# A change to a kernel

A Trainium2 kernel in raw Bass. Each change is traced through the code before it is run; then its result is given, and at the end why.

## The inputs

From the reference program:

~~~python
kernel_name = 'mk_adaln_d1_jaxref_r4_1d2b17'
_drawn_inputs = setup_inputs
def setup_inputs(seed: int=0):
    np.random.seed(seed)
    _w = jnp.asarray
    def _L0_attn_setup():
        import jax, jax.numpy as jnp
        import numpy as np
        HIDDEN = 1024
        HEAD_DIM = 128
        N_Q_HEADS = 32
        N_KV_HEADS = 8
        SLIDING_WINDOW = 256
        ROPE_THETA = 10000.0
        BATCH, SEQ = (1, 512)
        def _rope(t, pos):
            d = t.shape[-1]
            half = d // 2
            inv_freq = ROPE_THETA ** (-jnp.arange(half, dtype=jnp.float32) / half)
            ang = pos[:, None].astype(jnp.float32) * inv_freq[None, :]
            cos = jnp.cos(ang)[None, :, None, :]
            sin = jnp.sin(ang)[None, :, None, :]
            t1, t2 = (t[..., :half], t[..., half:])
            return jnp.concatenate([t1 * cos - t2 * sin, t1 * sin + t2 * cos], axis=-1)
        key = jax.random.key(seed)
        ks = jax.random.split(key, 5)
        w_scale = HIDDEN ** (-0.5)
        return {'x': jax.random.normal(ks[0], (BATCH, SEQ, HIDDEN), jnp.float32), 'wq': jax.random.normal(ks[1], (HIDDEN, N_Q_HEADS * HEAD_DIM), jnp.float32) * w_scale, 'wk': jax.random.normal(ks[2], (HIDDEN, N_KV_HEADS * HEAD_DIM), jnp.float32) * w_scale, 'wv': jax.random.normal(ks[3], (HIDDEN, N_KV_HEADS * HEAD_DIM), jnp.float32) * w_scale, 'wo': jax.random.normal(ks[4], (N_Q_HEADS * HEAD_DIM, HIDDEN), jnp.float32) * w_scale}
    _L0_attn_in = _L0_attn_setup()
    def _L0_ffn_setup():
        import jax, jax.numpy as jnp
        import numpy as np
        N_EXPERTS = 8
        TOP_K = 2
        D_MODEL = 1024
        RANK = 64
        key = jax.random.key(seed)
        k0, k1, k2, k3 = jax.random.split(key, 4)
        inputs = jax.random.normal(k0, (4, 512, D_MODEL), dtype=jnp.float32)
        gate_w = jax.random.normal(k1, (N_EXPERTS, D_MODEL), dtype=jnp.float32) * 0.02
        lora_A = jax.random.normal(k2, (N_EXPERTS, RANK, D_MODEL), dtype=jnp.float32) * 0.02
        lora_B = jax.random.normal(k3, (N_EXPERTS, D_MODEL, RANK), dtype=jnp.float32) * 0.02
        return {'inputs': inputs, 'gate_w': gate_w, 'lora_A': lora_A, 'lora_B': lora_B}
    _L0_ffn_in = _L0_ffn_setup()
    _L0_c = _w((lambda *s: np.random.randn(*s).astype(np.float32) * 0.05)(4, 1024))
    _L0_wmod = _w((lambda *s: np.random.randn(*s).astype(np.float32) * 0.05)(1024, 6 * 1024) * 1024 ** (-0.5))
    _d = {'L0_attn_x': _L0_attn_in['x'], 'L0_attn_wq': _L0_attn_in['wq'], 'L0_attn_wk': _L0_attn_in['wk'], 'L0_attn_wv': _L0_attn_in['wv'], 'L0_attn_wo': _L0_attn_in['wo'], 'L0_ffn_gate_w': _L0_ffn_in['gate_w'], 'L0_ffn_lora_A': _L0_ffn_in['lora_A'], 'L0_ffn_lora_B': _L0_ffn_in['lora_B'], 'L0_c': _L0_c, 'L0_wmod': _L0_wmod}
    _x0 = _d['L0_attn_x']
    _d['L0_attn_x'] = jax.random.normal(jax.random.fold_in(jax.random.key(seed), 1), (4, 512, 1024), dtype=_x0.dtype)
    del _x0
    return _d
def setup_inputs(seed=0):
    import zlib
    import numpy as np
    out = dict(_drawn_inputs(seed))
    spreads = {}
    factors = {'L0_ffn_gate_w': 3.524, 'L0_ffn_lora_A': 3.049, 'L0_ffn_lora_B': 3.055}
    for name, (base, spread) in spreads.items():
        noise = np.random.default_rng([zlib.crc32(name.encode()), seed]).standard_normal(out[name].shape)
        drawn = base * np.exp(spread * noise) if base else spread * noise
        out[name] = jnp.asarray(drawn.astype(out[name].dtype))
    for name, factor in factors.items():
        out[name] = (out[name] * factor).astype(out[name].dtype)
    return out
~~~

## The kernel

This version passes the check below. Parts that the changes do not touch are left out, as marked.

~~~python
from contextlib import ExitStack
import numpy as np
import concourse.bass as bass
from concourse import mybir
F32 = mybir.dt.float32
F32R = mybir.dt.float32r
U32 = mybir.dt.uint32
ALU = mybir.AluOpType
ACT = mybir.ActivationFunctionType
P = 128
BATCH, SEQ, D = 4, 512, 1024
HEADS, KV = 32, 8
GQ = HEADS // KV
# ... lines 14 to 50 left out
        "iota": np.tile(np.arange(E, dtype=np.float32), (P, 1)),
    }
def adaln_block(nc, x, wq, wk, wv, wo, gate_wT, lora_aT, lora_bT, c, wmod, cos, sin, mask, ident, iota, out):
    x_rows = x.rearrange("b s d -> (b s) d")
    out_rows = out.rearrange("b s d -> (b s) d")
    mod_d = nc.dram_tensor("mod_scratch", (6 * BATCH, D), F32, kind="Internal").ap()
    x1_d = nc.dram_tensor("x1_scratch", (BATCH * SEQ, D), F32, kind="Internal").ap()
    w_d = {kind: [nc.dram_tensor(f"w_{kind}_{z}_scratch", (KV * P, cols), F32, kind="Internal").ap() for z in ("hi", "lo")]
           for kind, cols in (("v", KT * HD), ("k", KT * HD), ("q", KT * GQ * HD), ("o", GQ * D))}
    hT_d = [nc.dram_tensor(f"hT_{z}_scratch", (BATCH * P, KT, SEQ), F32, kind="Internal").ap() for z in ("hi", "lo")]
    with ExitStack() as top:
        def sb(stack, name, shape, dt=F32):
            return stack.enter_context(nc.sbuf_tensor(name, shape, dt))
        def sem(name):
            return top.enter_context(nc.semaphore(name))
        bank = [top.enter_context(nc.psum_tensor(f"bank{i}", [P, 512], F32)) for i in range(8)]
        ident_t = sb(top, "ident_t", [P, P])
        modT = [sb(top, f"modT{l}", [P, BATCH, 2, KT]) for l in range(2)]
        cT = sb(top, "cT", [P, KT, 32])
        modcur = sb(top, "modcur", [P, 1, 2, KT])
        st2 = sb(top, "st2", [P, QT, 2, 6])
        mv2 = sb(top, "mv2", [P, BATCH, QT, 2])
        lnv2 = sb(top, "lnv2", [P, 6, BATCH * QT])
        mvb = sb(top, "mvb", [P, QT, 2])
        STATS2 = 4 * QT + 1
        s_id = sem("s_id")
        def plain(ins):
            return ins.wait_op(s_id, 16, "sem-ge")
        s_wm = [sem(f"s_wm{i}") for i in range(4)]
        s_c0 = sem("s_c0"); s_sig = sem("s_sig"); s_sil = sem("s_sil"); s_ct = sem("s_ct"); s_ctc = sem("s_ctc")
        s_mm0 = sem("s_mm0"); s_mr0 = sem("s_mr0"); s_mt0 = sem("s_mt0"); s_mod0 = sem("s_mod0")
        s_wp = [sem(f"s_wp{i}") for i in range(4)]
        s_mm1 = sem("s_mm1"); s_mr1 = sem("s_mr1"); s_mt1 = sem("s_mt1"); s_mod1 = sem("s_mod1")
        s_gt = sem("s_gt"); s_gs = sem("s_gs"); s_md = [sem("s_md0"), sem("s_md1")]
        LNB = [5, 6, 3, 4, 7]
        LATE = (2, 5, 3, 4)
        LATE_BANK = [7, 5, 5, 5]
# ... lines 88 to 93 stand in the diff
            eng.dma_start(acc[:, i % 4, :], late_source(i)).then_inc(s_wp[i % 4], 16)
        def p0_sp(eng):
            eng.dma_start(c_in[:], c.rearrange("b (k p) -> (b k) p", p=P)).then_inc(s_c0, 16)
            eng.dma_start(ident_t[:], ident).then_inc(s_id, 16)
            load_chunk(eng, 0, 5, 0)
            for k in range(KT):
                if k >= 4:
                    eng.wait_ge(s_mm0, k - 3)
                eng.dma_start(wm[k % 4][:], wmod[k * P:(k + 1) * P, 0:2 * D]).then_inc(s_wm[k % 4], 16)
                if k == 3:
                    for t, src in ((cos_t, cos), (sin_t, sin), (mask_t, mask)):
# ... lines 105 to 120 stand in the diff
            first_chunk(eng, False)
            act_ln_sqrt(eng, 0)
            for j in (0, 1, 2):
                act_chunk(eng, 0, j)
            eng.wait_ge(s_mm0, KT)
            eng.activation(swapped[0][:], bank[2][:], ACT.Copy).then_inc(s_mr0, 1)
            for k in range(KT):
                act_ln_chunk(eng, 0, k, LNB[k % 5])
                if k in (3, 5):
                    act_chunk(eng, 0, 3 if k == 3 else 4)
# ... lines 131 to 142 stand in the diff
                              row[32 * j:32 * j + BATCH, :]).then_inc(s_md[q], 16)
        def dve_late_gate(eng, q, row, mabs, msgn):
            raw = bank[LATE_BANK[q]][:, 0:256]
            eng.wait_ge(s_mm1, KT * (q + 1))
            v = 5 * q
            eng.tensor_scalar(mabs, raw, -1.0, None, ALU.mult).then_inc(s_gt, 1)
            eng.tensor_scalar(msgn, raw, 0.0, 2.0, ALU.is_ge, ALU.mult).then_inc(s_gt, 1)
            eng.wait_ge(s_gt, v + 2)
            eng.tensor_tensor(mabs, mabs, raw, ALU.max).then_inc(s_gt, 1)
            eng.tensor_scalar(msgn, msgn, -1.0, None, ALU.add).then_inc(s_gt, 1)
            eng.wait_ge(s_gt, v + 4)
            eng.tensor_scalar(mabs, mabs, 0.25, None, ALU.max).then_inc(s_gt, 1)
            eng.wait_ge(s_gt, v + 5)
            eng.tensor_tensor(row, msgn, mabs, ALU.mult).then_inc(s_gs, 1)
        def dve_late_columns(eng, q):
            s = LATE[q] % 3
            eng.wait_ge(s_mt1, q - 1)
            src = bank[6][:, 0:256].rearrange("p (c j q) -> p j c q", c=2, j=4)
            for j in range(4):
                dst = modT[1][:, :, s, 2 * j:2 * j + 2].rearrange("p b c -> p c b")
                eng.tensor_scalar(dst, src[:, j, :, 0:BATCH], float(s), None, ALU.add).then_inc(s_mod1, 1)
        def p0_dve(eng):
            eng.memset(cT[:], 0.0).then_inc(s_sil, 1)
            eng.wait_ge(s_sig, 1)
            eng.tensor_scalar(c_sig[:], c_sig[:], 1.0, None, ALU.add).then_inc(s_sil, 1)
            eng.wait_ge(s_sil, 2)
            eng.reciprocal(c_sig[:], c_sig[:]).then_inc(s_sil, 1)
            eng.wait_ge(s_sil, 3)
            eng.tensor_tensor(c_in[:], c_in[:], c_sig[:], ALU.mult).then_inc(s_sil, 1)
            eng.wait_ge(s_ct, 1)
            eng.tensor_copy(cT[:, :, 0:BATCH], bank[1][:, 0:KT * BATCH].rearrange("p (b k) -> p k b", b=BATCH)).then_inc(s_ctc, 1)
            dve_ln_stats(eng, 0, 1, lambda t: None)
            dve_ln_normalise(eng, 0)
            eng.wait_ge(s_mt0, 1)
            src = bank[1][:].rearrange("p (c j q) -> p j c q", c=4, j=4)
            for s in range(2):
                for j in range(2):
                    dst = modT[0][:, :, s, 4 * j:4 * j + 4].rearrange("p b c -> p c b")
                    eng.tensor_scalar(dst, src[:, 2 * s + j, :, 0:BATCH], float(s), None, ALU.add).then_inc(s_mod0, 1)
            eng.wait_ge(s_mod0, 4)
            dve_ln_mod(eng, 0)
            for k in range(KT):
                dve_ln_chunk(eng, 0, k)
# ... lines 186 to 192 stand in the diff
                dve_mask(eng, 0, u)
            for u in range(EARLY):
                dve_recip(eng, 0, u)
            for u in range(EARLY):
                dve_normalise(eng, 0, u)
        def pe_slice(eng, i, rows):
            q, k = divmod(i, KT)
            for j in range(4):
                m = eng.matmul(bank[LATE_BANK[q]][32 * j:32 * j + 32, 0:256], cT[:, k, :], rows[:, j * 256:(j + 1) * 256],
                               start=k == 0, stop=k == KT - 1)
            m.then_inc(s_mm1, 1)
        def pe_gate_slice(eng, i):
            if i == 0:
                eng.wait_ge(s_h, KT)
            eng.wait_ge(s_wp[i % 4], 16 * (i // 4 + 1))
            pe_slice(eng, i, acc[:, i % 4, :])
        def pe_late_turn(eng, q, row):
            eng.wait_ge(s_mr1, q - 1)
            for cc in range(2):
                m = eng.transpose(bank[6][:, cc * P:(cc + 1) * P], row[:, cc * P:(cc + 1) * P], ident_t[:])
            m.then_inc(s_mt1, 1)
        def p0_pe(eng):
            eng.wait_ge(s_id, 16)
            eng.wait_ge(s_sil, 4)
            eng.transpose(bank[1][:, 0:KT * BATCH], c_in[:], ident_t[0:KT * BATCH, 0:KT * BATCH]).then_inc(s_ct, 1)
            eng.wait_ge(s_ctc, 1)
            for k in range(KT):
                eng.wait_ge(s_wm[k % 4], 16 * (k // 4 + 1))
                for j in range(4):
                    m = eng.matmul(bank[2][32 * j:32 * j + 32, :], cT[:, k, :], wm[k % 4][:, j * 512:(j + 1) * 512],
                                   start=k == 0, stop=k == KT - 1)
                m.then_inc(s_mm0, 1)
            for k in range(5):
                pe_ln_chunk(eng, 0, k, LNB[k], 5)
            eng.wait_ge(s_mr0, 1)
            for cc in range(4):
                m = eng.transpose(bank[1][:, cc * P:(cc + 1) * P], swapped[0][:, cc * P:(cc + 1) * P], ident_t[:])
            m.then_inc(s_mt0, 1)
            eng.wait_ge(s_mod0, 4)
            eng.wait_ge(s_split, 2)
            for k in range(KT):
                eng.wait_ge(s_h, k + 1)
                if k + 5 < KT:
                    pe_ln_chunk(eng, 0, k + 5, LNB[k], 5)
                if k % 2 == 0:
                    eng.wait_ge(s_split, 4 + k // 2)
                mk = mm3(eng, bank[0][:], sl(w_k, lambda t: t[:, k, :]), sl(hT, lambda t: t[:, k, :]), k == 0, k == KT - 1)
                if k == KT - 1:
# ... lines 241 to 251 stand in the diff
                pe_scores(eng, 0, u)
            pe_project(eng, 0, "V", w_v, slice(0, HD), 1, {})
        p1 = ExitStack()
        def sl(pair, f):
            return tuple(f(t) for t in pair)
        def split_pair(stack, name, shape):
            return sb(stack, name + "_hi", shape, F32R), sb(stack, name + "_lo", shape, F32R)
        with ExitStack() as a:
            wm = [sb(a, f"wm{i}", [P, 2 * D]) for i in range(4)]
        w_o = split_pair(p1, "w_o", [P, GQ, D])
        qo = split_pair(p1, "qo", [P, GQ, SEQ])
        kt_ = split_pair(p1, "kt_", [P, SEQ])
        v_ = split_pair(p1, "v_", [P, QT, HD])
        w_q = split_pair(p1, "w_q", [P, KT, GQ * HD])
        w_k = split_pair(p1, "w_k", [P, KT, HD])
        w_v = split_pair(p1, "w_v", [P, KT, HD])
        hT = split_pair(p1, "hT", [P, KT, SEQ])
        acc = sb(p1, "acc", [P, QT, D])
        stage = [sb(p1, f"stage{i}", [P, 1024]) for i in range(2)]
        swapped = [sb(p1, f"swapped{i}", [P, SEQ]) for i in range(2)]
        rotated = [sb(p1, f"rotated{i}", [P, SEQ]) for i in range(2)]
        with ExitStack() as a:
            c_in = sb(a, "c_in", [BATCH * KT, P])
            c_sig = sb(a, "c_sig", [BATCH * KT, P])
            mrow = sb(a, "mrow", [P, 256])
            mabs = sb(a, "mabs", [P, 256])
            msgn = sb(a, "msgn", [P, 256])
        prob = sb(p1, "prob", [P, GQ, 3 * P])
        cos_t = sb(p1, "cos_t", [P, SEQ])
        sin_t = sb(p1, "sin_t", [P, SEQ])
        mask_t = sb(p1, "mask_t", [P, 3 * P])
        nbias = sb(p1, "nbias", [P, UNITS])
        rowsum = sb(p1, "rowsum", [P, UNITS])
        rrow = sb(p1, "rrow", [P, UNITS])
        stats = sb(p1, "stats", [P, QT, 2, 6])
        mv = sb(p1, "mv", [P, QT, 2])
# ... lines 288 to 294 left out
        with ExitStack() as a:
            lx = sb(a, "lx", [P, D])
            lf = sb(a, "lf", [P, KT, P])
            l_hi, l_lo = split_pair(a, "l", [P, KT, P])
        p1.close()
        part_row, part_abs, part_sgn = (lf[:, 2 * i:2 * i + 2, :].rearrange("p k n -> p (k n)") for i in range(3))
        s_cst = sem("s_cst")
        s_stage = [sem("s_stage0"), sem("s_stage1")]
        s_split = sem("s_split")
        s_proj = sem("s_proj")
        s_wo = sem("s_wo")
        s_act = sem("s_act")
        s_dve = sem("s_dve")
        s_swp = sem("s_swp"); s_rs = sem("s_rs"); s_ra = sem("s_ra"); s_rh = sem("s_rh")
        s_qk = sem("s_qk")
        s_vt = sem("s_vt"); s_vh = sem("s_vh"); s_v = sem("s_v")
        s_S = sem("s_S"); s_msk = sem("s_msk"); s_exp = sem("s_exp"); s_rl = sem("s_rl"); s_nrm = [sem(f"s_nrm{h}") for h in range(GQ)]
        s_T = sem("s_T"); s_pth = sem("s_pth"); s_ptl = sem("s_ptl"); s_pv = sem("s_pv"); s_oh = sem("s_oh"); s_ol = sem("s_ol")
        s_xb = [sem(f"s_xb{t}") for t in range(QT)]
        s_ga = sem("s_ga"); s_x1 = sem("s_x1")
        s_ln = sem("s_ln"); s_sq = sem("s_sq"); s_xn = sem("s_xn"); s_lnT = sem("s_lnT"); s_lna = sem("s_lna"); s_lnh = sem("s_lnh"); s_h = sem("s_h")
        s_fin = sem("s_fin"); s_acc0 = sem("s_acc0"); s_mc1 = sem("s_mc1")
        LN_STEPS = 3 * QT + 8
        s_wor = sem("s_wor"); s_st2 = sem("s_st2")
        s_lx = sem("s_lx"); s_lst = sem("s_lst"); s_lsq = sem("s_lsq"); s_lxn = sem("s_lxn"); s_lt = sem("s_lt")
        s_laf = sem("s_laf"); s_lhi = sem("s_lhi"); s_llo = sem("s_llo"); s_hst = sem("s_hst"); s_hl = [sem(f"s_hl{i}") for i in range(KT // 2)]
        TILE_STEPS = 3 + 8
        s_ws = [sem(f"s_ws{j}") for j in range(NC)]
        s_dv = sem("s_dv"); s_dk = sem("s_dk"); s_do = sem("s_do"); s_vk = sem("s_vk"); s_lw = [sem("s_lw0"), sem("s_lw1")]; s_dq = [sem(f"s_dq{c}") for c in range(KT // 2)]
        def bank_free(eng, n, name):
            before = {"Q1": 1, "Q2": 2, "Q3": 3, "V": 4}
            if name in before:
                eng.wait_ge(s_rs, 5 * n + before[name])
        def chunk_source(j, g):
            if j == 0 or j == 5:
                w = wv if j == 0 else wk
                return w[:, bass.ds(g * HD, HD)].rearrange("(k p) n -> p k n", p=P), "p (k n) -> p k n", dict(n=HD)
            if j <= 4:
                k = 2 * (j - 1)
                return wq[k * P:(k + 2) * P, bass.ds(g * GQ * HD, GQ * HD)].rearrange("(k p) n -> p k n", p=P), "p (k n) -> p k n", dict(k=2)
            return wo[bass.ds(g * GQ * HD + (j - 6) * HD, HD), :], None, None
        def load_chunk(eng, slot, j, g):
            src, pat, kw = chunk_source(j, g)
            dst = stage[slot][:]
            if pat:
# ... lines 340 to 346 stand in the diff
                return (w_v if j == 0 else w_k)[z][:].bitcast(F32).rearrange("p k n -> p (k n)")
            if j <= 4:
                return w_q[z][:, 2 * (j - 1):2 * j, :].bitcast(F32).rearrange("p k n -> p (k n)")
            return w_o[z][:, j - 6, :].bitcast(F32)
        def kept(j, z, g):
            kind, c = ("v", 0) if j == 0 else ("k", 0) if j == 5 else ("q", j - 1) if j <= 4 else ("o", j - 6)
            return w_d[kind][z][bass.ds(g * P, P), c * 1024:(c + 1) * 1024]
        def sp_keep(eng, j, g):
            for z in range(2):
                eng.dma_start(kept(j, z, g), flat(j, z)).then_inc(s_ws[j], 16)
        def sp_fetch(eng, j, g, landed):
            for z in range(2):
                eng.dma_start(flat(j, z), kept(j, z, g)).then_inc(landed, 16)
        def sp_tile_load(eng, n, rows):
            eng.wait_ge(s_pv, QT * n)
            eng.dma_start(lx[:], rows).then_inc(s_lx, 16)
        def sp_tile_store(eng, b, t):
# ... lines 364 to 370 stand in the diff
            sp_fetch(eng, 0, n % KV, s_dv)
            eng.wait_ge(s_proj, 6 * n + 2)
            sp_fetch(eng, 5, (n + 1) % KV, s_dk)
            if before_o:
# ... lines 375 to 380 stand in the diff
                i = KT * q + k
                c = i - KT
                if c >= 2:
                    eng.wait_ge(s_mm1, i - 1)
                eng.dma_start(stage[c % 2][:], late_source(i)).then_inc(s_lw[c % 2], 16)
        def sp_reload(eng, b1):
            n = b1 * KV
            eng.wait_ge(s_vk, n - 1)
            eng.wait_ge(s_hst, 32 * QT * b1)
            for q in range(KT // 2):
                if q == KT // 4:
                    eng.wait_ge(s_proj, 6 * n + 1)
                for z in range(2):
                    eng.dma_start(hT[z][:, 2 * q:2 * q + 2, :].bitcast(F32), hT_d[z][bass.ds(b1 * P, P), 2 * q:2 * q + 2, :]).then_inc(s_hl[q], 16)
        def sp_groups(eng, b, rows, store):
            for t in range(QT):
                n = b * KV + 1 + t
                sp_direct_group(eng, n, lambda: sp_tile_load(eng, n, rows(t)))
                if store:
                    sp_tile_store(eng, b, t)
            if store:
                with eng.Fori(1 + QT, KV) as g:
                    sp_direct_group(eng, b * KV + g)
            else:
# ... lines 405 to 412 stand in the diff
            last = BATCH - 1
            for j in range(NC - 2):
                eng.wait_ge(s_split, j + 3)
                sp_keep(eng, j, 0 if j != 5 else 1)
            for t in range(QT):
                n = 1 + t
                for j in range(NC):
                    if j == 2:
                        sp_tile_load(eng, n, x_tile(0, t))
                    sp_chunk(eng, n, j)
                    jj, nn = (NC - 2 + j, n - 1) if j < 2 else (j - 2, n)
                    sp_keep(eng, jj, (nn + 1) % KV if jj == 5 else nn)
                sp_tile_store(eng, 0, t)
            with eng.Fori(1 + QT, KV) as n:
                for j in range(NC):
                    sp_chunk(eng, n, j)
                    jj, nn = (NC - 2 + j, n - 1) if j < 2 else (j - 2, n)
                    sp_keep(eng, jj, (nn + 1) % KV if jj == 5 else nn)
            for j in (NC - 2, NC - 1):
                eng.wait_ge(s_split, 10 * (KV - 1) + j + 3)
                sp_keep(eng, j, KV - 1)
            sp_reload(eng, 1)
            for j in range(NC):
                eng.wait_ge(s_ws[j], 32 * KV)
            sp_direct_group(eng, KV)
            with eng.Fori(1, last) as b:
                sp_groups(eng, b, lambda t: x_tile(b, t), True)
                sp_reload(eng, b + 1)
                sp_direct_group(eng, (b + 1) * KV)
            eng.wait_ge(s_x1, 16 * QT + 16)
            sp_groups(eng, last, lambda t: x1_d[t * P:(t + 1) * P, :], False)
        s_hi = sem("s_hi")
        def chunk(j):
            slot = (1 + j) % 2
            if j == 0:
                dst = sl(w_v, lambda w: w[:])
            elif j <= 4:
                dst = sl(w_q, lambda w: w[:, 2 * (j - 1):2 * j, :])
            elif j == 5:
                dst = sl(w_k, lambda w: w[:])
            else:
                dst = sl(w_o, lambda w: w[:, j - 6, :])
            src = stage[slot][:]
            if len(dst[0].shape) == 3:
                src = src.rearrange("p (k n) -> p k n", n=dst[0].shape[2])
            return slot, dst, src
        def act_chunk(eng, n, j):
            slot, dst, src = chunk(j)
            if j == 0:
                eng.wait_ge(s_proj, 6 * n + 1)
            elif j == 5:
                eng.wait_ge(s_proj, 6 * n + 2)
            elif j == 6:
                eng.wait_ge(s_wo, 8 * n + 1)
            if not (isinstance(n, int) and n == 0):
                eng.wait_ge(s_ws[j], 32 * n)
            eng.wait_ge(s_stage[slot], 16 * (5 * n + (1 + j) // 2 + 1))
            eng.activation(dst[0], src, ACT.Copy).then_inc(s_hi, 1)
        def pool_chunk(eng, n, j):
            slot, dst, src = chunk(j)
            eng.wait_ge(s_hi, 10 * n + j + 2)
            eng.tensor_tensor(dst[1], src, dst[0].bitcast(F32), ALU.subtract).then_inc(s_split, 1)
        def first_chunk(eng, pool):
            slot, dst, src = chunk(5)
            if pool:
                eng.wait_ge(s_hi, 1)
                eng.tensor_tensor(dst[1], src, dst[0].bitcast(F32), ALU.subtract).then_inc(s_split, 1)
# ... lines 480 to 488 stand in the diff
                pool_chunk(eng, 0, j)
            eng.wait_ge(s_mm1, KT)
            plain(eng.memset(acc[:], 0.0)).then_inc(s_acc0, 1)
# ... lines 492 to 499 stand in the diff
            with eng.Fori(1, BATCH) as b:
                eng.wait_ge(s_fin, 2 * QT * b)
                plain(eng.memset(acc[:], 0.0)).then_inc(s_acc0, 1)
        def mm3(eng, o, st, mv_, start, stop):
            eng.matmul(o, st[0], mv_[0], start=start, stop=False)
            eng.matmul(o, st[0], mv_[1], start=False, stop=False)
            return eng.matmul(o, st[1], mv_[0], start=False, stop=stop)
        def pe_project(eng, n, name, w, cols, bk, waits, between=lambda k: None):
            bank_free(eng, n, name)
            for k in range(KT):
                if k in waits:
                    eng.wait_ge(*waits[k])
                m = mm3(eng, bank[bk][:], sl(w, lambda t: t[:, k, cols]), sl(hT, lambda t: t[:, k, :]), k == 0, k == KT - 1)
                if k == KT - 1:
                    m.then_inc(s_proj, 1)
                between(k)
        SBANK = [bank[2], bank[3], bank[4]]
        def pe_tile(eng, n, i):
            eng.wait_ge(s_lxn, i + 1)
            eng.wait_ge(s_ptl, UNITS * (n + 1))
            for k in range(KT):
                m = eng.transpose(bank[5 + k // 4][:, (k % 4) * P:(k % 4 + 1) * P], lx[:, k * P:(k + 1) * P], ident_t[:])
            m.then_inc(s_lt, 1)
        def wo_bank(half, fill):
            return bank[1] if fill and half < FILL else SBANK[half % 3]
        def pe_wo(eng, n, half, fill, direct):
            t, c = divmod(half, 2)
            if half == 0:
                if direct:
                    eng.wait_ge(s_do, 128 * (n - (KV - 1)))
                else:
                    eng.wait_ge(s_split, 10 * n + 12)
            if c == 0:
                eng.wait_ge(s_ol, QT * n + t + 1)
            if fill and 1 <= half < FILL:
                eng.wait_ge(s_wor, 8 * n + half + 1)
# ... lines 536 to 573 left out
        def pe_attention(eng, n, k_at, fill, k_direct, b1=None, o_direct=True):
            for u in range(UNITS):
# ... lines 576 to 583 left out
                if u in k_at:
                    k = k_at.index(u)
                    if k == 0:
                        if k_direct:
                            eng.wait_ge(s_dk, 32 * (n - (KV - 1)))
                        else:
                            eng.wait_ge(s_split, 10 * n + 8)
# ... lines 591 to 608 left out
        def pe_qv(eng, n, direct, tile=None, part=None):
            for h in range(GQ):
                def between(k):
                    if part is not None and h < 3 and k % 4 == 3:
                        pe_part_slice(eng, KT * part + 2 + 2 * h + k // 4)
                    if part in (2, 3) and h == 3 and k == 5:
                        pe_late_turn(eng, part, part_row)
# ... lines 616 to 618 left out
                if h == 0:
                    waits = {2 * q: (s_dq[q], 32 * (n - (KV - 1))) if direct else (s_split, 10 * n + 4 + q) for q in range(4)}
# ... lines 621 to 634 left out
        def pe_ln_chunk(eng, b1, k, bk, depth=2):
# ... lines 636 to 666 left out
        def pe_groups(eng, b, ln):
# ... lines 668 to 675 left out
            if not ln:
                for g in range(1 + QT, KV):
# ... lines 678 to 684 left out
                    pe_qv(eng, n, True, part=q)
# ... lines 686 to 693 left out
        def act_rope(eng, n, r, split, early=True):
# ... lines 695 to 701 left out
            eng.activation(swapped[slot][half:HD, :], bk[0:half, :], ACT.Copy).then_inc(s_act, 1)
            if split and 1 <= r < GQ:
                act_chunk(eng, n, 5 + r)
            if r == GQ and early:
                for u in range(EARLY):
                    act_exp(eng, n, u)
            dst = kt_[0][:] if r == 0 else qo[0][:, r - 1, :]
            eng.wait_ge(s_ra, 5 * n + r + 1)
            eng.activation(dst, rotated[slot][:], ACT.Copy).then_inc(s_rh, 1)
            if split and r == GQ - 1:
                act_chunk(eng, n, NC - 1)
        def act_exp(eng, n, u):
            w = P * len(key_tiles(u // GQ))
            tile = prob[:, u % GQ, 0:w]
            eng.wait_ge(s_msk, UNITS * n + u + 1)
            eng.activation(tile, tile, ACT.Exp, bias=nbias[:, u:u + 1], scale=-1.0,
                           accum_out=rowsum[:, u:u + 1]).then_inc(s_exp, 1)
        def act_project_split(eng, n, tile=None):
            for j in (0, 1):
                act_chunk(eng, n, j)
            act_rope(eng, n, 0, True)
            act_chunk(eng, n, 2)
            if tile is not None:
                act_tile_sqrt(eng, tile)
            for j in (3, 4, 5):
                act_chunk(eng, n, j)
            for r in range(1, 1 + GQ):
                act_rope(eng, n, r, True)
                if r <= 2 and tile is not None:
                    act_tile(eng, tile, range(4 * (r - 1), 4 * r))
            if tile is not None:
                eng.wait_ge(s_hst, 32 * (tile + 1))
        def act_project(eng, n, batch_done=None, tile=None, part=None):
            act_rope(eng, n, 0, False)
            if tile is not None:
                act_tile_sqrt(eng, tile)
            for r in range(1, 1 + GQ):
# ... lines 739 to 746 stand in the diff
                if r == 2 and batch_done is not None:
                    act_store_x1(eng, batch_done)
            if tile is not None:
                eng.wait_ge(s_hst, 32 * (tile + 1))
            if part == 1:
                eng.wait_ge(s_md[1], 64)
        def act_tile_sqrt(eng, i):
            eng.wait_ge(s_lst, TILE_STEPS * i + 4)
            eng.activation(lnv[:, 1, 0:1], lnv[:, 0, 0:1], ACT.Sqrt).then_inc(s_lsq, 1)
        def act_tile(eng, i, ks):
            eng.wait_ge(s_lt, i + 1)
            for k in ks:
                ins = eng.activation(lf[:, k, :], bank[5 + k // 4][:, (k % 4) * P:(k % 4 + 1) * P], ACT.Identity,
                                     bias=modcur[:, 0, 0, k:k + 1], scale=modcur[:, 0, 1, k:k + 1])
            if ks[-1] == KT - 1:
                ins.then_inc(s_laf, 1)
                eng.wait_ge(s_laf, i + 2)
                eng.activation(l_hi[:], lf[:], ACT.Copy).then_inc(s_lhi, 1)
        def act_attention(eng, n, b, more=True):
            for s in range(UNITS + LAG):
                if s == LA:
                    eng.wait_ge(s_proj, 6 * n + 7)
                    eng.wait_ge(s_qk, 5 * n + 4)
                    eng.activation(swapped[1][:], bank[1][:], ACT.Copy).then_inc(s_act, 1)
                if s == V_TURN:
                    eng.wait_ge(s_vt, n + 1)
                    eng.activation(v_[0][:], bank[7][:].rearrange("p (t d) -> p t d", d=HD), ACT.Copy).then_inc(s_act, 1)
                u = s - LAG
                if 0 <= u < UNITS:
                    i, h = divmod(u, GQ)
                    eng.wait_ge(s_T, UNITS * n + u + 1)
                    if h == 0 and i >= 2:
                        eng.wait_ge(s_pv, QT * n + i - 1)
                    if u == 0:
                        eng.wait_ge(s_x1, 16 * QT * b + 16)
                    nk = len(key_tiles(i))
                    eng.activation(pT[i % 2][0][:, 0:nk, h * P:(h + 1) * P],
# ... lines 784 to 830 left out
        def act_groups(eng, b, ln):
# ... lines 832 to 842 left out
            else:
                for g in range(1 + QT, KV):
                    n = b * KV + g
                    act_attention(eng, n - 1, b)
                    act_project(eng, n, part=g - QT)
# ... lines 848 to 855 left out
        def dve_rope(eng, n, r, early=True, between=lambda: None):
# ... lines 857 to 878 left out
            eng.tensor_tensor(lo, rotated[slot][:], hi.bitcast(F32), ALU.subtract).then_inc(s_qk, 1)
        def dve_wo(eng, n, half, fill=True):
# ... lines 881 to 884 left out
        def dve_outputs(eng, n, i):
            eng.wait_ge(s_oh, QT * n + i + 1)
            o = OBANK[:].rearrange("p (h q) -> p h q", q=P)
            eng.tensor_tensor(qo[1][:, :, i * P:(i + 1) * P], o, qo[0][:, :, i * P:(i + 1) * P].bitcast(F32),
                              ALU.subtract).then_inc(s_ol, 1)
# ... lines 890 to 904 left out
        def dve_attention(eng, n, b, last=False, fill=True):
            for s in range(EARLY + 1, UNITS + LAG):
# ... lines 907 to 915 left out
                if 0 <= u < UNITS:
# ... lines 917 to 920 left out
                    eng.tensor_tensor(lo, bank[5 + u % 2][:, 0:nk * P].rearrange("p (b q) -> p b q", q=P), hi.bitcast(F32),
                                      ALU.subtract).then_inc(s_ptl, 1)
                if s < UNITS + 1:
                    dve_normalise(eng, n, s - 1)
                if s == V_TURN:
                    eng.wait_ge(s_act, 7 * n + 7)
                    eng.tensor_tensor(v_[1][:], bank[7][:].rearrange("p (t d) -> p t d", d=HD), v_[0][:].bitcast(F32),
                                      ALU.subtract).then_inc(s_v, 1)
# ... lines 929 to 968 left out
        def dve_ln_chunk(eng, b1, k):
            eng.wait_ge(s_lnh, KT * b1 + k + 1)
            eng.tensor_tensor(hT[1][:, k, :], rotated[k % 2][:], hT[0][:, k, :].bitcast(F32), ALU.subtract).then_inc(s_h, 1)
        def dve_tile(eng, i, between):
            eng.wait_ge(s_llo, i + 1)
            ln_ops(eng, lambda _: lx, stats[:, 0:1], mv[:, 0:1], lnv[:, :, 0:1], TILE_STEPS, TILE_STEPS * i, s_lst, 1,
                   lambda _: eng.wait_ge(s_lx, 16 * (i + 1)), between, lambda _: None)
            eng.tensor_scalar(lx[:], lx[:], lnv[:, 3, 0:1], lnv[:, 5, 0:1], ALU.mult, ALU.add).then_inc(s_lxn, 1)
        def dve_tile2(eng, g):
            eng.wait_ge(s_lx, 16 * (QT * (BATCH - 1) + g))
            dve_stats2(eng, 0, lx, mvb[:, 0, :], 4 * g - 3)
            eng.wait_ge(s_st2, 4 * g)
            eng.tensor_copy(mv2[:, 0, bass.ds(g - 1, 1), :].rearrange("p o s -> p (o s)"), mvb[:, 0, :]).then_inc(s_st2, 1)
        def dve_tile_lo(eng, i):
            eng.wait_ge(s_lhi, i + 1)
            eng.tensor_tensor(l_lo[:], lf[:], l_hi[:].bitcast(F32), ALU.subtract).then_inc(s_llo, 1)
        def dve_boundary(eng, b):
            n = b * KV + (KV - 1)
            dve_rope(eng, n + 1, 0)
            for half in range(FILL, 8):
                dve_wo(eng, n, half)
                if half in (5, 6):
                    dve_residual(eng, b, half - 5, b + 2)
            for t in (2, 3):
                dve_residual(eng, b, t, b + 2)
            for r in range(1, 1 + GQ):
                dve_rope(eng, n + 1, r)
        def dve_split_groups(eng):
            with eng.Fori(1, 1 + QT) as n:
                dve_attention(eng, n - 1, 0, fill=False)
                eng.wait_ge(s_acc0, 1)
                dve_wo(eng, n - 1, 0, False)
                dve_wo(eng, n - 1, 1, False)
                dve_rope(eng, n, 0, between=lambda: dve_wo(eng, n - 1, 2, False))
                def between():
                    dve_wo(eng, n - 1, 3, False)
                    eng.wait_ge(s_lsq, n)
                dve_tile(eng, n - 1, between)
# ... lines 1007 to 1012 stand in the diff
                dve_wo(eng, n - 1, 0, False)
                dve_wo(eng, n - 1, 1, False)
                dve_rope(eng, n, 0, between=lambda: dve_wo(eng, n - 1, 2, False))
                for half in range(3, 8):
                    dve_wo(eng, n - 1, half, False)
                for r in range(1, 1 + GQ):
                    dve_rope(eng, n, r)
            dve_attention(eng, KV - 1, 0)
        def p1_dve(eng):
            last = BATCH - 1
            eng.wait_ge(s_laf, 1)
            dve_ln_mod(eng, 1)
            dve_split_groups(eng)
            dve_boundary(eng, 0)
            with eng.Fori(1, last) as b:
                eng.wait_ge(s_laf, b * QT + 1)
                dve_ln_mod(eng, b + 1)
                dve_groups(eng, b, True)
                dve_boundary(eng, b)
            dve_groups(eng, last, False)
        def dve_group(eng, n, b, part=None):
            dve_attention(eng, n - 1, b)
            dve_rope(eng, n, 0)
            for half in range(FILL, 8):
                dve_wo(eng, n - 1, half)
            for r in range(1, 1 + GQ):
                if part in (2, 3) and r == GQ:
                    dve_late_columns(eng, part)
                dve_rope(eng, n, r)
                if part == 1 and r == 3:
                    dve_late_gate(eng, 1, part_row, part_abs, part_sgn)
        def dve_groups(eng, b, ln):
            with eng.Fori(1, 1 + QT) as g:
                n = b * KV + g
                dve_attention(eng, n - 1, b)
                dve_rope(eng, n, 0)
# ... lines 1049 to 1060 left out
                for r in range(1, 1 + GQ):
                    if ln and r == 3:
                        dve_tile_lo(eng, i)
# ... lines 1064 to 1165 left out
        def act_normalise2(eng, t, tiles=range(QT)):
# ... lines 1167 to 1227 left out
        def p2_pool(eng):
            eng.wait_ge(u_gh, 1)
            eng.tensor_tensor(gT[1][:], g_raw[:], gT[0][:].bitcast(F32), ALU.subtract).then_inc(u_gl, 1)
            for c in range(4):
                eng.wait_ge(u_ah, c + 1)
                ks = slice(2 * c, 2 * c + 2)
                eng.tensor_tensor(aT_lo[:, ks, :], a_raw[:, ks, :], aT_hi[:, ks, :].bitcast(F32), ALU.subtract).then_inc(u_al, 1)
            for c in range(ET):
                eng.wait_ge(u_bh, c + 1)
                eng.tensor_tensor(bT_lo[:, c, :], b_raw[:, c, :], bT_hi[:, c, :].bitcast(F32), ALU.subtract).then_inc(u_bl, 1)
# ... lines 1238 to 1249 left out
        def dve_chain2(eng, r, part):
# ... lines 1251 to 1254 left out
            if part == 0:
# ... lines 1256 to 1276 left out
        def dve_h2(eng, t, k):
            eng.wait_ge(u_lnh, KT * t + k + 1)
            eng.tensor_tensor(h2_lo[k][:], hf[k % 2][:], h2_hi[k][:].bitcast(F32), ALU.subtract).then_inc(u_h2, 1)
        def dve_gate(eng, t):
# ... lines 1281 to 1294 left out
            do(eng.tensor_tensor(gv[:, 0, :], top8[:, :, 1], top8[:, :, 0], ALU.subtract))
# ... lines 1296 to 1319 left out
        def dve_u(eng, t, i):
            g = t * QT + i
            eng.wait_ge(u_uh, g + 1)
            eng.tensor_tensor(usT[g % 3][1][:], bank[5][:].rearrange("p (c q) -> p c q", q=P), usT[g % 3][0][:].bitcast(F32),
                              ALU.subtract).then_inc(u_ul, 1)
# ... lines 1325 to 1336 left out
        def p2_dve(eng):
# ... lines 1338 to 1346 left out
            for t in range(BATCH):
# ... lines 1348 to 1352 left out
                if t1 < BATCH:
# ... lines 1354 to 1358 left out
                    for part in range(2):
                        dve_chain2(eng, t1, part)
# ... lines 1361 to 1459 left out
        def _(eng):
            eng.sem_inc(s_split, 1)
            eng.sem_inc(s_llo, 1)
# ... lines 1463 to 1510 left out
~~~

## The check

Each version is built for the chip and then run in the instruction-level simulator with its race detector on. The run must end, and the outputs must be finite and agree with the reference within bounds. A version can fail by a data race, a semaphore race, a deadlock, NaN or inf, wrong values, a read of memory that it has not written, or a refusal by the build. The simulator fills memory that was never written with NaN and refuses most reads of bytes that still belong to an earlier tile.

## Change 1, to the kernel above

~~~diff
--- before.py
+++ after.py
@@ -88,6 +88,10 @@
         def late_source(i):
             part, k = LATE[i // KT], i % KT
             return wmod[k * P:(k + 1) * P, part * D:(part + 1) * D]
+        def first_load(eng, j):
+            if j:
+                eng.wait_ge(s_split, j)
+            load_chunk(eng, (1 + j) % 2, j, 1 if j == 5 else 0)
         def gate_slice(eng, i):
             if i >= 4:
                 eng.wait_ge(s_mm1, i - 3)
@@ -105,16 +109,14 @@
                         eng.dma_start(t[:], src).then_inc(s_cst, 16)
                 j = {3: 0, 4: 1, 6: 2}.get(k)
                 if j is not None:
-                    eng.wait_ge(s_split, j + 1)
-                    load_chunk(eng, (1 + j) % 2, j, 0)
+                    first_load(eng, j)
             for j in (3, 4):
-                eng.wait_ge(s_split, j + 1)
-                load_chunk(eng, (1 + j) % 2, j, 0)
+                first_load(eng, j)
             for i in range(KT):
                 gate_slice(eng, i)
-                for j in {3: (5, 6), 5: (7,), 7: (8, 9)}.get(i, ()):
-                    eng.wait_ge(s_split, j + 1)
-                    load_chunk(eng, (1 + j) % 2, j, 1 if j == 5 else 0)
+                for j in {3: (5, 6), 7: (7, 8, 9)}.get(i, ()):
+                    first_load(eng, j)
+            sp_store_gate(eng, 0, mrow)
         def p0_act(eng):
             eng.wait_ge(s_c0, 16)
             eng.activation(c_sig[:], c_in[:], ACT.Exp, scale=-1.0).then_inc(s_sig, 1)
@@ -131,12 +133,10 @@
             act_rope(eng, 0, 0, True)
             act_chunk(eng, 0, 5)
             for r in range(1, 1 + GQ):
-                if r == GQ:
-                    act_store_gate(eng, 0, mrow)
                 act_rope(eng, 0, r, True, False)
             for u in range(EARLY):
                 act_exp(eng, 0, u)
-        def act_store_gate(eng, q, row):
+        def sp_store_gate(eng, q, row):
             eng.wait_ge(s_gs, q + 1)
             for j in range(4):
                 eng.dma_start(mod_d[LATE[q] * BATCH:(LATE[q] + 1) * BATCH, j * 256:(j + 1) * 256],
@@ -186,7 +186,7 @@
             eng.wait_ge(s_cst, 48)
             for r in range(1 + GQ):
                 dve_rope(eng, 0, r, False)
-                if r == 3:
+                if r == 2:
                     dve_late_gate(eng, 0, mrow[:], mabs[:], msgn[:])
             eng.wait_ge(s_md[0], 64)
             for u in range(EARLY + 1):
@@ -241,11 +241,12 @@
                     mk.then_inc(s_proj, 1)
                 mq = mm3(eng, bank[1][:], sl(w_q, lambda t: t[:, k, 0:HD]), sl(hT, lambda t: t[:, k, :]), k == 0, k == KT - 1)
             mq.then_inc(s_proj, 1)
+            for i in range(4):
+                pe_gate_slice(eng, i)
             for h in range(1, GQ):
                 def gate(k, h=h):
-                    if h < 3 and k % 4 == 3:
-                        for i in (4 * h + k // 2 - 5, 4 * h + k // 2 - 4):
-                            pe_gate_slice(eng, i)
+                    for i in {(1, 7): (4, 5), (2, 3): (6, 7)}.get((h, k), ()):
+                        pe_gate_slice(eng, i)
                 pe_project(eng, 0, f"Q{h}", w_q, slice(h * HD, (h + 1) * HD), 1 - h % 2, {}, gate)
             eng.wait_ge(s_wor, 1)
             for u in range(LA):
@@ -340,7 +341,7 @@
                 dst = dst.rearrange(pat, **kw)
             eng.dma_start(dst, src).then_inc(s_stage[slot], 16)
         def sp_chunk(eng, n, j):
-            eng.wait_ge(s_split, 10 * n + j + 1)
+            eng.wait_ge(s_split, 10 * n + j)
             load_chunk(eng, (1 + j) % 2, j, (n + 1) % KV if j == 5 else n % KV)
         def flat(j, z):
             if j in (0, 5):
@@ -364,7 +365,7 @@
             eng.wait_ge(s_llo, b * QT + t + 2)
             for z, tile in enumerate((l_hi, l_lo)):
                 eng.dma_start(hT_d[z][bass.ds((b + 1) * P, P), :, t * P:(t + 1) * P], tile[:].bitcast(F32)).then_inc(s_hst, 16)
-        def sp_direct_group(eng, n, before_o=None):
+        def sp_direct_group(eng, n, before_o=None, with_o=lambda j: None):
             eng.wait_ge(s_proj, 6 * n + 1)
             for j in range(1, 5):
                 sp_fetch(eng, j, n % KV, s_dq[j - 1])
@@ -375,6 +376,7 @@
                 before_o()
             eng.wait_ge(s_wo, 8 * n + 1)
             for j in range(6, NC):
+                with_o(j)
                 sp_fetch(eng, j, n % KV, s_do)
         def sp_part_slices(eng, q, ks):
             for k in ks:
@@ -405,8 +407,10 @@
                 for g in range(1 + QT, KV):
                     q = g - QT
                     sp_part_slices(eng, q, (0, 1))
-                    sp_direct_group(eng, b * KV + g, lambda: sp_part_slices(eng, q, (2, 3)))
-                    sp_part_slices(eng, q, (4, 5, 6, 7))
+                    sp_direct_group(eng, b * KV + g, lambda: sp_part_slices(eng, q, (2, 3)),
+                                    lambda j: sp_part_slices(eng, q, {6: (4, 5), 8: (6,), 9: (7,)}.get(j, ())))
+                    if q == 1:
+                        sp_store_gate(eng, 1, part_row)
         def x_tile(b, t):
             return x_rows[bass.ds((b + 1) * SEQ + t * P, P), :]
         def p1_sp(eng):
@@ -480,9 +484,6 @@
             else:
                 eng.wait_ge(s_stage[slot], 16)
                 eng.activation(dst[0], src, ACT.Copy).then_inc(s_hi, 1)
-        def pool_tile(eng, i):
-            eng.wait_ge(s_lhi, i + 1)
-            eng.tensor_tensor(l_lo[:], lf[:], l_hi[:].bitcast(F32), ALU.subtract).then_inc(s_llo, 1)
         def p1_pool(eng):
             first_chunk(eng, True)
             for j in range(NC):
@@ -492,8 +493,6 @@
             with eng.Fori(1, 1 + QT) as n:
                 for j in range(NC):
                     pool_chunk(eng, n, j)
-                    if j == 7:
-                        pool_tile(eng, n - 1)
             with eng.Fori(1 + QT, KV) as n:
                 for j in range(NC):
                     pool_chunk(eng, n, j)
@@ -739,8 +738,6 @@
                 if part in (2, 3) and r == 3:
                     eng.wait_ge(s_mm1, KT * (part + 1))
                     eng.activation(part_row, bank[LATE_BANK[part]][:, 0:256], ACT.Copy).then_inc(s_mr1, 1)
-                if part == 1 and r == GQ:
-                    act_store_gate(eng, 1, part_row)
                 act_rope(eng, n, r, False)
                 if r <= 2 and tile is not None:
                     act_tile(eng, tile, range(4 * (r - 1), 4 * r))
@@ -1007,6 +1004,8 @@
                 for half in range(4, 8):
                     dve_wo(eng, n - 1, half, False)
                 for r in range(1, 1 + GQ):
+                    if r == 3:
+                        dve_tile_lo(eng, n - 1)
                     dve_rope(eng, n, r)
             with eng.Fori(1 + QT, KV) as n:
                 dve_attention(eng, n - 1, 0, fill=False)
~~~

### Trace

1. Hunks in order.
 - `first_load(eng, j)`: waits `s_split >= j` (nothing for j = 0), then loads `stage[(1+j)%2]`.
 - `p0_sp`: the phase-0 chunk loads go through `first_load` in place of `wait_ge(s_split, j + 1)`; chunk 7 moves after gate slice 7; the gate store comes last on SP.
 - `p0_act`: the gate store leaves ACT; the function becomes `sp_store_gate` (`mod_d`, `s_gs`, `s_md`).
 - `p0_dve`: `dve_late_gate` moves from r = 3 to r = 2 (bank 7, `s_mm1`).
 - `p0_pe`: gate slices 0-3 run before Q1, 4-5 at Q1 k = 7, 6-7 at Q2 k = 3.
 - `sp_chunk`: the wait becomes `10 * n + j` instead of `10 * n + j + 1`.
 - `sp_direct_group` gains `with_o`; late slices 4-7 sit among the w_o fetches; the second gate store moves to SP.
 - `pool_tile` is removed from Pool and its use from `p1_pool`.
 - `act_project` loses its gate store.
 - `dve_split_groups` gains `dve_tile_lo(eng, n - 1)` at r = 3.

2. Count of `s_split`. The printed `eng.sem_inc(s_split, 1)` gives 1. `first_chunk(eng, True)` on Pool gives 2. Then `pool_chunk(0, j)` gives j + 3: chunk 0 gives 3, chunk 1 gives 4, chunk 9 gives 12. PE agrees: `eng.wait_ge(s_split, 2)` for the first w_k, `4 + k // 2` for the Q chunks, and `10 * n + 12` for chunk 9. The starting 1 is therefore real and is still there after the change, as no hunk touches it.

3. Stage slots. Slot 0 holds chunk 5 (first), then 1, 3, 5, 7, 9; slot 1 holds 0, 2, 4, 6, 8. Loading chunk j overwrites chunk j-2. Chunk j-2 is read by ACT (`eng.activation(dst[0], src, ACT.Copy)`) and last by Pool (`eng.tensor_tensor(dst[1], src, ...)`), whose increment brings `s_split` to j + 1. The old wait, j + 1, was exactly that release. The new wait, j, names chunk j-3, which lives in the other slot.

4. Does some other wait cover the missing count? First case: j = 1 at k = 4. SP has issued `load_chunk(eng, 0, 5, 0)` into stage[0], then waits `s_mm0 >= 1`, issues wm 4, waits `s_split >= 1`, and loads chunk 1 into stage[0]. The value 1 is the starting increment alone. `s_mm0 >= 1` comes from a PE matmul that waited on `s_id`, `s_sil`, `s_ctc` and `s_wm[0]`; PE's own `eng.wait_ge(s_split, 2)` comes later in its program. The `s_sil`/`s_ctc` chain starts from `s_c0` and the c_in arithmetic on ACT and DVE. Could ACT's place in that chain help? `s_sig` is produced by the Exp before `first_chunk(eng, False)`, so it says nothing of the chunk. No path leads from Pool's read of stage[0], or ACT's, to the second DMA. The Trainium skill's DMA page states that two DMAs through the same engine are not ordered and that the completion semaphore is the ordering available; sharing the SP queue does not help against Pool's read or ACT's. This is an unordered write against Pool's read of stage[0].

5. Next trips: j = 2 (k = 6) waits `s_split >= 2`, first w_k done, yet it overwrites stage[1], holding chunk 0, whose Pool read gives 3. `s_mm0 >= 3` adds nothing. j = 4 waits 4 (chunk 1 done) and overwrites chunk 2, whose release is 5. The same gap appears every time.

6. Does the shared `s_stage[slot]` go wrong too? ACT waits 16 for chunk 0 and 32 for chunk 2. With load 2 possibly in flight beside load 0 on `s_stage[1]`, partial increments from both may meet 16, which that page warns of for two DMAs on one semaphore. This is a semaphore ambiguity, arising from the same early wait; the write to stage[1] precedes its own increment.

7. `sp_chunk` in phase 1, n = 1, j = 2: the wait is 12. That value is chunk 9 of group 0; chunk 0 of group 1 gives 13. The load overwrites stage[1] holding chunk 0 of group 1. After it, `sp_keep(eng, jj, ...)` with jj = 0 stores both halves of w_v by DMA without a wait of its own. Formerly the 13 covered Pool's write of w_v lo; now the DMA reads w_v lo unordered with `eng.tensor_tensor(dst[1], ...)`. Middle trip n = 3, j = 6: wait 36, keep of chunk 4, whose split gives 37. Last trip n = 7, j = 9: wait 79, keep of chunk 7, whose split gives 80. A second unordered pair, in w_v, w_k, w_q and w_o lo.

8. Gate moves in phase 0. Could the earlier slices deadlock? SP slices 0-3 need no `s_mm1`; PE takes them after Q0. SP then waits `s_split >= 5` (chunk 2) and `>= 6` (chunk 3), both issued by ACT before its rope. Slice 4 needs `s_mm1 >= 1`, slice 7 needs 4. PE takes 4-5 in Q1 and 6-7 in Q2. DVE's gate after rope r = 2 needs `s_mm1 >= 8`, reached in Q2, whose bank needs `s_rs >= 2`, from rope 0 and 1. No cycle closes there. Chunks 7-9 wait 7, 8, 9, the last being chunk 6, which ACT converts in rope r = 1. It resolves.

9. Gate store on SP: `s_gs >= 1` follows DVE's write of mrow, and the DMA reads SBUF and writes DRAM, which is legal. DVE still waits `s_md[0] >= 64` before its masks write prob over the mrow space; four DMAs of 16 meet that. This closes.

10. `dve_tile_lo` in the split groups: it waits `s_lhi >= n`, produced by `act_tile` at r = 2 after `act_rope(eng, n, 2)`, which needs DVE's rope r = 2, already issued. It increments `s_llo` once per tile, as `pool_tile` did, so `s_llo` counts keep. SBUF operands on DVE are legal. The cycle suspicion closes by that order. Some lines of `act_rope` and `dve_rope` are left out, so this rests on the printed waits.

11. Weighing. The early waits of steps 4 and 7 are off by one against the release count that the rest of the kernel uses, and nothing printed restores it. The first meeting is chunk 1's DMA into stage[0] against chunk 5's data (the ACT and Pool reads), in phase 0. The order is absent on every schedule, so a race detector that follows ordering sees it whether or not the timing bites. The ambiguity of `s_stage[1]` comes from the same lowered wait but later, with chunk 2's load. The forecast is a data race on the stage buffers.

Verdict before the run: it fails with a data race (chance of passing: 4 in 100).

### Result

The version failed with a data race.

~~~text
RaceCondition: Single-core race (core 0)
WRITE(stage0) without proper synchronization with prior op READ(stage0) which is Pool instruction #6, but this WRITE is only synchronized with Pool instructions through #4. The current op is SDMA packets on HWDGE queue of SP (qSPDynamicHW) engines 0,1,2,3,4,5,6,7,8,9,10,11,12,13,14,15 (#12 on engine 0).
Prior Instruction I-1175 :  PL TensorTensor wait:S[s_hi]>=1 out=[dt.float32r@w_k_lo_set:[[1024, 128], [1, 1024]]] in=[dt.float32@stage0_set:[[1024, 128], [1, 1024]], dt.float32@w_k_hi_set:[[1024, 128], [1, 1024]]] op=AluOpType.subtract  update:S[s_split]++1
Current Instruction I-66 :  SP DMACopy wait:S[s_split]>=1 out=[dt.float32@stage0_set:[[1024, 128], [512, 2], [1, 512]]] in=[dt.float32@in_wq_set:[[4096, 128], [524288, 2], [1, 512]]] queue=qSPDynamicHW mode=Copy oob_is_err=True cce_op=AluOpType.bypass single_packet=False ant_dge_precooked=True  update:S[s_stage0]+=16
~~~

## Why change 1 failed

Another version passed the same check. Against the failing version:

~~~diff
--- before.py
+++ after.py
@@ -89,8 +89,7 @@
             part, k = LATE[i // KT], i % KT
             return wmod[k * P:(k + 1) * P, part * D:(part + 1) * D]
         def first_load(eng, j):
-            if j:
-                eng.wait_ge(s_split, j)
+            eng.wait_ge(s_split, j + 1)
             load_chunk(eng, (1 + j) % 2, j, 1 if j == 5 else 0)
         def gate_slice(eng, i):
             if i >= 4:
@@ -341,7 +340,7 @@
                 dst = dst.rearrange(pat, **kw)
             eng.dma_start(dst, src).then_inc(s_stage[slot], 16)
         def sp_chunk(eng, n, j):
-            eng.wait_ge(s_split, 10 * n + j)
+            eng.wait_ge(s_split, 10 * n + j + 1)
             load_chunk(eng, (1 + j) % 2, j, (n + 1) % KV if j == 5 else n % KV)
         def flat(j, z):
             if j in (0, 5):
~~~

The fault is in `first_load`: `if j: eng.wait_ge(s_split, j)`. The code decides the count. `eng.sem_inc(s_split, 1)` gives 1, `first_chunk(eng, True)` gives 2, and `pool_chunk(0, j)` gives j + 3. Chunk j reuses the stage slot of chunk j - 2, or of the first chunk 5 when j = 1, so its release value is j + 1.

For j = 1 the wait is `s_split>=1`, which the starting increment alone meets. I-66 may then write stage0 while Pool's I-1175, which raises `s_split` to 2, still reads it. The message says so: the write is synchronized with Pool only through #4, the read is #6. `s_mm0 >= 1` does not pass through that Pool read.

Hunk 1 puts back `eng.wait_ge(s_split, j + 1)`. Hunk 2 does the same in `sp_chunk`, where `10 * n + j` let the load overwrite chunk j - 2 early and let `sp_keep` read the lo weights before Pool wrote them (not run). Both are cures: the wait now names the last reader of the slot.

A chip is exposed too. The Trainium skill's pages have the engines unsynchronized except through semaphores, so the DMA can replace words Pool has not yet subtracted. Whether timing would bite is not run.

The trace in hindsight. Step 4 decided the case: chunk 1's load waits for 1, the starting increment, while Pool's read of stage[0] gives 2; I-66 and I-1175 are that pair.

Recounted: step 5, releases 3 and 5 against waits 2 and 4; step 7, waits 12, 36 and 79 against splits 13, 37 and 80. All hold.

The second fault of step 7 and the shared-semaphore doubt of step 6 are not in the message (not run). The passing version has neither there: its waits are one higher, and `s_split >= 3` implies chunk 0 has landed.

The passing version keeps the gate moves and `dve_tile_lo`, so the closures of steps 8 to 10 stand in the simulator. Step 10 rested partly on left-out rope lines, as it said.

To carry over. When a change lowers a semaphore threshold that guards a reused staging slot, count the semaphore from its starting increments and check that the new value still names the last reader of that same slot, and the last writer of anything a following DMA reads under the same wait.
